# Grouped state-space mixer with gated normalisation, followed by a quantised feed-forward block

A Trainium2 kernel in raw Bass, and a series of changes to it. Each change is traced through the code, then its result is given.

The kernel normalises 1024 tokens, projects them, and runs a state-space mixer over 8 groups of 8 channel tiles, with a gated projection back to the residual after each group; a chunked feed-forward block then follows. The PE writes projections, exponent differences and outputs into PSUM banks, ScalarE takes exponentials and tanh, VectorE does the convolutions, masks and decay products, Pool does the gating and most of the squares, and the sync engine issues the loads. Ordering between engines is explicit: each producer raises a semaphore on completion and each consumer waits for a count. `Tally` turns a group, tile and event number into that count, with initial `sem_inc` calls standing for buffers that start free.

## The inputs

The reference program's inputs, by name, type and shape:

~~~text
L0_attn_x: float32 [4, 256, 512]
L0_attn_in_proj_w: float32 [18560, 512]
L0_attn_conv_w: float32 [10240, 1, 4]
L0_attn_conv_b: float32 [10240]
L0_attn_dt_bias: float32 [128]
L0_attn_A_log: float32 [128]
L0_attn_D: float32 [128]
L0_attn_norm_w: float32 [8192]
L0_attn_out_proj_w: float32 [512, 8192]
L0_ffn_w1: float32 [1792, 512]
L0_ffn_w1_scale: float32 [14, 4]
L0_ffn_w3: float32 [1792, 512]
L0_ffn_w3_scale: float32 [14, 4]
L0_ffn_w2: float32 [512, 1792]
L0_ffn_w2_scale: float32 [4, 14]
~~~

## The kernel

This version passes the check below. Parts that the changes do not touch are left out, as marked.

~~~python
from contextlib import ExitStack
import concourse.bass as bass
from concourse import mybir
F32 = mybir.dt.float32
F32R = mybir.dt.float32r
BF16 = mybir.dt.bfloat16
ALU = mybir.AluOpType
ACT = mybir.ActivationFunctionType
AX = mybir.AxisListType.X
P = 128
B, S, HID = 4, 256, 512
H, HD, N, G, K = 128, 64, 128, 8, 4
INTER = H * HD
TOK = B * S
HALF = TOK // 2
TT = TOK // P
KD = HID // P
TILES = INTER // P
TPG = TILES // G
PAR = K + 3
FF = 1792
FC = 256
NFC = FF // FC
QB = 128
FP8_MAX = 448.0
EPS = 1e-5
UNITS = 6
SLOT = [0, 1, 2, 3, 0, 1]
# ... lines 29 to 31 left out
    def at(self, g, j, n):
        return g * (TPG * self.step + self.win) + j * self.step + (self.start + n)
    def window(self, g, n):
        return g * (TPG * self.step + self.win) + (TPG * self.step + self.start + n)
# ... lines 36 to 52 left out
def mamba_ffn(nc, x, win, wdt, par, parbc, dt_bias, a_log, wout, w1, w3, w2, s1, s3, s2, out):
    rows_r = nc.dram_tensor("rows_r", (3, H, TOK), BF16, kind="Internal").ap()
    rows_l = nc.dram_tensor("rows_l", (3, B, H, 3, P), BF16, kind="Internal").ap()
    with ExitStack() as ctx:
        def sb(name, shape, dt=F32):
            return ctx.enter_context(nc.sbuf_tensor(name, shape, dt))
        def sem(name):
            return ctx.enter_context(nc.semaphore(name))
# ... lines 61 to 76 left out
        M = sb("M", [P, 4, HALF])
# ... lines 78 to 119 left out
        ht_lo = g_lo[:, :, 0:2, :]
        def bank(name):
            return ctx.enter_context(nc.psum_tensor(name, [P, HALF], F32))
        proj = [bank("proj0"), bank("proj1")]
        diff = [bank("diff0"), bank("diff1")]
        ybank = [bank("y0"), bank("y1")]
        trb = bank("trb")
        misc = bank("misc")
        xbank = proj + diff
        bc_banks = ((diff, proj), (proj, diff))
        s_x = [sem(f"x{t}_loaded") for t in range(TT)]
        s_par = sem("params_loaded")
        s_wdt = sem("wdt_loaded")
        s_ffs = sem("ffn_scales_loaded")
        s_const = sem("consts_made")
        s_wdt_split = sem("wdt_split")
        n1 = {k: sem(f"norm1_{k}") for k in ("var", "rstd", "x", "turned", "upper", "lower")}
        n2 = {k: sem(f"norm2_{k}") for k in ("var", "rstd", "x", "turned", "upper", "lower")}
        s_dve = sem("vector_chain")
# ... lines 139 to 143 left out
        s_dtt = sem("dt_transposed")
        s_dtv = sem("dt_biased")
        s_abs = sem("softplus_abs")
        s_th = sem("softplus_tanh")
# ... lines 148 to 163 left out
        ready = Tally(sem("proj_ready"), 8, 4, 4)
        taken = Tally(sem("proj_taken"), 8, 4, 4)
        tap = Tally(sem("tap_done"), 6, 2, 4)
        convs = Tally(sem("conv_inner"), 12, 4, 8)
        tanh = Tally(sem("tanh_done"), 8, 4, 4)
        silu = Tally(sem("silu_done"), 6, 2, 4)
        turned = Tally(sem("hs_transposed"), 0, 2)
        xdts = Tally(sem("xdt_done"), 1, 2)
        dready = Tally(sem("diff_ready"), 0, UNITS)
        dtaken = Tally(sem("diff_taken"), 2, UNITS)
        edone = Tally(sem("exp_done"), 0, 4)
        mdone = Tally(sem("decay_done"), 0, UNITS)
        yready = Tally(sem("y_ready"), 1, 3)
        ysum = Tally(sem("y_summed"), 2, 2)
        gdone = Tally(sem("gated_done"), 2, 2)
        sqs = Tally(sem("squares_done"), 0, 2)
        sacc = Tally(sem("squares_added"), 2, 2)
        woraw = Tally(sem("wo_raw_loaded"), 0, 16)
        woscaled = Tally(sem("wo_scaled"), 0, 1)
        wohi = Tally(sem("wo_upper"), 0, 1)
        wolo = Tally(sem("wo_lower"), 1, 1)
# ... lines 185 to 209 left out
        def halves(t, h):
            return t[:, h * HALF:(h + 1) * HALF]
        def per_batch(ap):
            return ap.rearrange("p (b s) -> p b s", b=2)
        @block.sync
        def _(sp):
            for t in range(TT):
                sp.dma_start(resid[:, t, :], x[t * P:(t + 1) * P, :]).then_inc(s_x[t], 16)
                if t == 1:
                    sp.dma_start(wdt_raw, wdt).then_inc(s_wdt, 16)
                    sp.dma_start(bias_bc, dt_bias.partition_broadcast(P)).then_inc(s_par, 16)
                    sp.dma_start(nega_bc, a_log.partition_broadcast(P)).then_inc(s_par, 16)
            sp.dma_start(par_sb[:, :, :], par).then_inc(s_par, 16)
            sp.dma_start(parbc_sb[:, :, :, :], parbc).then_inc(s_par, 16)
            def load_pair(n, before):
                for i in range(2):
                    if before is not None:
                        sp.wait_ge(split.sem, before + (i - 1))
                    sp.dma_start(w_raw[:, i, :], win[n, i, :, :]).then_inc(s_raw[i], 16)
            for n in range(3):
                load_pair(n, 2 * n if n else None)
            def load_rows(t, par_):
                sp.dma_start(row_r[0:3, par_, :, :], rows_r[:, bass.ds(2 * t, 2), :]).then_inc(s_rowq[par_], 16)
# ... lines 233 to 245 left out
            sp.wait_ge(s_rows, 16 * 12)
            sp.wait_ge(s_const, 13)
            load_rows(0, 0)
            def step(g, j, par_, nxt, nxt2):
                sp.wait_ge(wolo.sem, wolo.at(g, j, 0))
                sp.dma_start(wo_raw[:, :], wout[TPG * g + j, :, :]).then_inc(woraw.sem, 16)
                if nxt:
                    sp.wait_ge(dready.sem, dready.at(g, j, 1))
                    load_rows(TPG * g + j + 1, 1 - par_)
                if nxt2:
                    load_pair(9 * g + j + 3, split.at(g, j, 0))
            def window(g, nxt):
                if nxt:
                    load_pair(9 * g + 11, split.window(g, 0))
            over_tiles(sp, step, window)
            sp.wait_ge(yready.sem, yready.window(G - 1, 0))
            sp.wait_ge(mdone.sem, mdone.window(G - 1, 0))
            def load_ffn(c, first):
                for w, src in enumerate((w1, w3, w2)):
# ... lines 265 to 267 left out
                    sp.dma_start(f_raw[w], src[c, :, :]).then_inc(f_ld[w], 16)
            sp.dma_start(s1_sb[:, :, :, :], s1.partition_broadcast(P)).then_inc(s_ffs, 16)
            sp.dma_start(s3_sb[:, :, :, :], s3.partition_broadcast(P)).then_inc(s_ffs, 16)
            sp.dma_start(s2_sb[:, :, :, :], s2.partition_broadcast(P)).then_inc(s_ffs, 16)
            load_ffn(0, True)
            with sp.Fori(1, NFC) as c:
                load_ffn(c, False)
# ... lines 275 to 278 left out
        @block.gpsimd
        def _(pool):
            e = nc.gpsimd
            pool.sem_inc(gdone.sem, 2)
            pool.sem_inc(sacc.sem, 2)
            pool.sem_inc(glo.sem, 2)
            pool.sem_inc(wolo.sem, 1)
            e.memset(ident[:, :], 0.0).then_inc(s_const, 1)
            e.memset(upto[:, :], 1.0).then_inc(s_const, 1)
            e.memset(after, 1.0).then_inc(s_const, 1)
            e.memset(minus_half[:, :], -0.5).then_inc(s_const, 1)
            pool.wait_ge(s_const, 4)
            e.affine_select(out=ident[:, :], in_=ident[:, :], compare_op=ALU.not_equal, fill=1.0,
                            base=0, pattern=[[-1, P]], channel_multiplier=1).then_inc(s_const, 1)
            e.affine_select(out=upto[:, :], in_=upto[:, :], compare_op=ALU.is_ge, fill=0.0,
                            base=0, pattern=[[1, P]], channel_multiplier=-1).then_inc(s_const, 1)
            e.affine_select(out=after, in_=after, compare_op=ALU.is_gt, fill=0.0,
                            base=0, pattern=[[-1, P]], channel_multiplier=1).then_inc(s_const, 1)
            def roots(n, at, first, count):
                pool.wait_ge(n["var"], at)
                cols = slice(first, first + count)
                e.tensor_tensor(rstd[:, cols], rstd[:, cols], minus_half[:, cols], ALU.pow).then_inc(n["rstd"], 1)
            roots(n1, 1, 0, TT // 2)
            roots(n1, 2, TT // 2, TT // 2)
            e.memset(row_r[:, :, :, :], 0.0).then_inc(s_const, 1)
            e.memset(row_l[:, :, :, :], 0.0).then_inc(s_const, 1)
            pool.wait_ge(s_const, 9)
            e.memset(row_l[0:3, :, :, :], 1.0).then_inc(s_const, 1)
            columns = row_r[:, :, :, :].rearrange("p a h (b f) -> p (a h) b f", b=B)
            for k in range(3):
                pool.wait_ge(s_const, 10 + k)
                e.affine_select(out=columns, in_=columns, compare_op=ALU.not_equal, fill=1.0, base=-3 - 4 * k,
                                pattern=[[0, 4], [-1, B], [0, S]], channel_multiplier=1).then_inc(s_const, 1)
            e.memset(ones[:, :], 1.0).then_inc(s_const, 1)
            e.memset(sqacc[:, :], 0.0).then_inc(zeroed.sem, 1)
            pool.wait_ge(s_wdt_split, 1)
# ... lines 315 to 334 left out
            def step(g, j, par_, nxt, nxt2):
                if nxt2:
                    split_pair(par_, split.at(g, j, 0))
                pool.wait_ge(wohi.sem, wohi.at(g, j, 1))
                e.tensor_tensor(wo_lo[:, bass.ds(j, 1), :].rearrange("p a f -> p (a f)"), wo_raw[:, :],
                                wo_hi[:, bass.ds(j, 1), :].rearrange("p a f -> p (a f)").bitcast(F32),
                                ALU.subtract).then_inc(wolo.sem, 1)
                pool.wait_ge(ghi.sem, ghi.at(g, 0, 0))
                pool.wait_ge(glo.sem, glo.at(g, 0, 0))
                for h in range(2):
                    pool.wait_ge(ysum.sem, ysum.at(g, j, h + 1))
                    pool.wait_ge(taken.sem, taken.at(g, j, 0))
                    e.tensor_tensor(gated[:, bass.ds(j, 1), h * HALF:(h + 1) * HALF],
                                    hs[:, par_:par_ + 1, h * HALF:(h + 1) * HALF],
                                    gate[:, par_:par_ + 1, h * HALF:(h + 1) * HALF], ALU.mult)\
                        .then_inc(gdone.sem, 1)
                for h in range(2 if nxt else 0):
                    pool.wait_ge(gdone.sem, gdone.at(g, j, h + 1))
                    pool.wait_ge(sacc.sem, sacc.at(g, j, h - 1))
                    pool.sem_inc(s_held_p)
                    one = gated[:, bass.ds(j, 1), h * HALF:(h + 1) * HALF]
                    e.tensor_tensor(sq[:, h:h + 1, :], one, one, ALU.mult).then_inc(sqs.sem, 1)
                pool.wait_ge(zeroed.sem, zeroed.at(g, 0, 0))
                for h in range(2):
                    pool.wait_ge(sqs.sem, sqs.at(g, j, h + 1))
                    pool.wait_ge(sacc.sem, sacc.at(g, j, h - 1))
                    e.tensor_tensor(halves(sqacc, h), halves(sqacc, h), sq[:, h, :], ALU.add)\
                        .then_inc(sacc.sem, 1)
            def window(g, nxt):
                def lower(i):
                    t, kk = i // 2, i % 2
                    pool.wait_ge(ghi.sem, ghi.window(g, i + 1))
                    if i == 0:
                        pool.wait_ge(gdone.sem, gdone.window(g, 0))
                    pool.wait_ge(gused.sem, gused.window(g, i - 1))
                    e.tensor_tensor(g_lo[:, kk, :, :], gated[:, 4 * kk:4 * kk + 4, t * P:(t + 1) * P],
                                    g_hi[:, kk, :, :].bitcast(F32), ALU.subtract).then_inc(glo.sem, 1)
                for i in range(16):
                    lower(i)
                    if i == 3:
                        pool.wait_ge(rdone.sem, rdone.window(g, 1))
                        e.tensor_tensor(rg[:, :], rg[:, :], minus_half[:, :], ALU.pow).then_inc(rroot.sem, 1)
                    if i in (8, 10) and nxt:
                        split_piece(1, i // 10, split.window(g, 0))
                    if not nxt:
                        if i == 5:
                            pool.wait_ge(s_ffs, 48)
                        if i in (5, 9):
                            dequantise(0, i // 8)
                        if i in (7, 11):
                            ffn_lower(0, 0, i // 8)
                        if i >= 4 and i % 2 == 0:
                            roots(n2, i // 2 - 1, i // 2 - 2, 1)
                if not nxt:
                    for t in range(TT - 2, TT):
                        roots(n2, t + 1, t, 1)
            def dequantise(c, w):
# ... lines 392 to 396 left out
                else:
                    raw = f_raw[w].rearrange("p (k n f) -> p k n f", k=2, n=4)
                    scale = sc[:, bass.ds(c, 1), :, :].rearrange("p a k n -> p (a k) n")
                shape = list(raw.shape)
                e.tensor_tensor(raw, raw, scale.unsqueeze(3).broadcast_to(shape), ALU.mult).then_inc(f_deq, 1)
            def ffn_lower(c, par_, w):
                pool.wait_ge(f_hid, 3 * c + w + 1)
# ... lines 404 to 406 left out
            def chunk(c, par_, nxt):
                dequantise(c, 2)
                ffn_lower(c, par_, 2)
                for w in range(2 if nxt else 0):
                    dequantise(c + 1, w)
                    ffn_lower(c + 1, 1 - par_, w)
            over_chunks(pool, chunk)
        @block.scalar
        def _(act):
            e = nc.scalar
            act.sem_inc(dtaken.sem, 2)
            act.sem_inc(ghi.sem, 1)
            def x_upper(n, t):
                act.wait_ge(n["turned"], t + 1)
                e.copy(xhi[:, :, t * P:(t + 1) * P],
                       xbank[t % 4][:, :].rearrange("p (k f) -> p k f", k=KD)).then_inc(n["upper"], 1)
            def upper_pair(slot, n):
                for i in range(2):
                    act.wait_ge(s_raw[i], 16 * n + 16)
                    e.copy(w_hi[:, slot, i, :], w_raw[:, i, :]).then_inc(upper.sem, 1)
# ... lines 427 to 431 left out
            upper_pair(1, 1)
            act.wait_ge(s_par, 64)
            e.activation(nega_bc, nega_bc, ACT.Exp).then_inc(s_expa, 1)
            for h in range(2):
                act.wait_ge(s_dtp, h + 1)
# ... lines 437 to 445 left out
            def tile_weights(t):
                return lambda k: par_sb[:, bass.ds(t, 1), k:k + 1].rearrange("p a b -> p (a b)")
            def bc_weights(g, i):
                return lambda k: parbc_sb[:, bass.ds(g, 1), i, k:k + 1].rearrange("p a b -> p (a b)")
            def hs_tanh(dst, h, ntaken):
                act.wait_ge(taken.sem, ntaken)
                e.activation(halves(dst, h), v[:, h, :], ACT.Tanh).then_inc(tanh.sem, 1)
            def gate_tanh(dst, h, nready):
                act.wait_ge(ready.sem, nready)
                e.activation(halves(dst, h), proj[h][:, :], ACT.Tanh, scale=0.5).then_inc(tanh.sem, 1)
            w = tile_weights(0)
            tap3(0, w, 1, None)
            tap3(1, w, 2, None)
            act.wait_ge(s_dtv, 2)
            e.activation(dte, dtv, ACT.Abs).then_inc(s_abs, 1)
            act.wait_ge(s_abs, 1)
            e.activation(dtq, dte, ACT.Tanh, scale=0.5).then_inc(s_th, 1)
            act.wait_ge(s_th, 1)
            e.activation(dte, dte, ACT.Exp, scale=-1.0).then_inc(s_exp, 1)
            hs_tanh(hs[:, 0, :], 0, 1)
            hs_tanh(hs[:, 0, :], 1, 2)
# ... lines 467 to 470 left out
            def bc_tile(g, i, r0, k0, s0):
                w = bc_weights(g, i)
                for h in range(2):
                    tap3(h, w, r0 + 2 * i + h + 1, s0 + 2 * i + h - 1, bc_banks[1][i])
                for h in range(2):
                    hs_tanh(bc[:, i, :], h, k0 + 2 * i + h + 1)
# ... lines 477 to 480 left out
            for h in range(2):
                e.copy(halves(acum, h), ybank[h][:, :]).then_inc(s_cumread, 1)
            e.copy(rev, misc[:, :]).then_inc(s_cumread, 1)
            act.wait_ge(s_cumread, 3)
            e.copy(r_part[:, 0, :], acum).then_inc(s_part[0], 1)
# ... lines 486 to 488 left out
            act.wait_ge(s_part[0], 2)
            e.activation(neg_part[:, 0, :], r_part[:, 0, :], ACT.Copy, scale=-1.0).then_inc(s_part[0], 1)
            act.wait_ge(s_rest, 1)
            e.copy(r_part[:, 1, :], rem).then_inc(s_part[1], 1)
# ... lines 493 to 497 left out
            act.wait_ge(s_part[1], 2)
            e.activation(neg_part[:, 1, :], r_part[:, 1, :], ACT.Copy, scale=-1.0).then_inc(s_part[1], 1)
            hs_tanh(bc[:, 1, :], 0, 7)
            act.wait_ge(s_part[2], 2)
            e.activation(neg_part[:, 2, :], r_part[:, 2, :], ACT.Copy, scale=-1.0).then_inc(s_part[2], 1)
            hs_tanh(bc[:, 1, :], 1, 8)
            upper_pair(1, 2)
            def step(g, j, par_, nxt, nxt2):
                def decay(q):
                    act.wait_ge(dready.sem, dready.at(g, j, q + 1))
                    e.activation(M[:, SLOT[q], :], diff[q % 2][:, :], ACT.Exp).then_inc(dtaken.sem, 1)
                def decays(q):
                    for n in (q, q + 1):
                        act.wait_ge(dready.sem, dready.at(g, j, n + 1))
                        if n == q:
                            act.wait_ge(yready.sem, yready.at(g, j, 0 if q == 0 else 1))
                        e.activation(M[:, SLOT[n], :], diff[n % 2][:, :], ACT.Relu, scale=-1.0)\
                            .then_inc(dtaken.sem, 1)
                    for n in (q, q + 1):
                        act.wait_ge(dtaken.sem, dtaken.at(g, j, n + 1))
                        e.activation(M[:, SLOT[n], :], M[:, SLOT[n], :], ACT.Exp, scale=-1.0)\
                            .then_inc(edone.sem, 1)
                decays(0)
                w = tile_weights(TPG * g + j + 1)
                if nxt:
                    tap3(0, w, ready.at(g, j, 1), silu.at(g, j, -1))
                decay(2)
                decay(3)
                if nxt:
                    tap3(1, w, ready.at(g, j, 2), silu.at(g, j, 0))
                    act.wait_ge(gdone.sem, gdone.at(g, j, 0))
                    hs_tanh(hs[:, 1 - par_, :], 0, taken.at(g, j, 1))
                if nxt2:
                    act.wait_ge(ready.sem, ready.at(g, j, 0))
                    upper_pair(par_, 9 * g + j + 3)
                decays(4)
                if nxt:
                    hs_tanh(hs[:, 1 - par_, :], 1, taken.at(g, j, 2))
                    gate_tanh(gate[:, 1 - par_, :], 0, ready.at(g, j, 3))
                act.wait_ge(woraw.sem, woraw.at(g, j, 16))
                act.wait_ge(gused.sem, gused.at(g, 0, 0))
                e.activation(wo_raw[:, :], wo_raw[:, :], ACT.Copy,
                             scale=par_sb[:, bass.ds(TPG * g + j, 1), K + 2:K + 3].rearrange("p a b -> p (a b)"))\
                    .then_inc(woscaled.sem, 1)
                if nxt:
                    gate_tanh(gate[:, 1 - par_, :], 1, ready.at(g, j, 4))
                act.wait_ge(woscaled.sem, woscaled.at(g, j, 1))
                e.copy(wo_hi[:, bass.ds(j, 1), :].rearrange("p a f -> p (a f)"), wo_raw[:, :])\
                    .then_inc(wohi.sem, 1)
                if not nxt:
                    for h in range(2):
                        act.wait_ge(gdone.sem, gdone.at(g, j, h + 1))
                        act.wait_ge(sacc.sem, sacc.at(g, j, h - 1))
                        e.activation(sq[:, h:h + 1, :], gated[:, bass.ds(j, 1), h * HALF:(h + 1) * HALF],
                                     ACT.Square).then_inc(sqs.sem, 1)
            def window(g, nxt):
                def g_upper(i):
                    t, kk = i // 2, i % 2
                    if i == 0:
                        act.wait_ge(gdone.sem, gdone.window(g, 0))
                    act.wait_ge(gused.sem, gused.window(g, i - 1))
                    act.wait_ge(glo.sem, glo.window(g, i - 1))
                    e.copy(g_hi[:, kk, :, :], gated[:, 4 * kk:4 * kk + 4, t * P:(t + 1) * P]).then_inc(ghi.sem, 1)
                if nxt:
                    act.wait_ge(yready.sem, yready.window(g, 0))
                    bc_tile(g + 1, 0, ready.window(g, 0), taken.window(g, 0), silu.window(g, 0))
                g_upper(0)
                g_upper(1)
                if nxt:
                    bc_tile(g + 1, 1, ready.window(g, 0), taken.window(g, 0), silu.window(g, 0))
                for i in range(2, 16):
                    g_upper(i)
                    if i == 7 and nxt:
                        upper_pair(1, 9 * g + 11)
                    if not nxt:
                        if i in (6, 10):
                            weights_upper(0, 0, i // 8)
                        if i >= 7 and i % 2:
                            x_upper(n2, (i - 7) // 2)
                if not nxt:
                    for t in range(TT - 3, TT):
                        x_upper(n2, t)
# ... lines 580 to 586 left out
            def tanh_half(c, t):
                act.wait_ge(f_gu, TT * c + t + 1)
                act.wait_ge(f_guf, TT * c + t + 1)
                e.activation(fh[:, t % 2, :], proj[t % 2][:, 0:FC], ACT.Tanh, scale=0.5).then_inc(f_th, 1)
            tanh_half(0, 0)
            def chunk(c, par_, nxt):
# ... lines 593 to 609 left out
        def _(pe):
# ... lines 611 to 615 left out
            CUM_AFTER = 6
# ... lines 617 to 620 left out
            def turn_x(n, t, src):
# ... lines 622 to 626 left out
                mm.then_inc(n["turned"], 1)
            pe.wait_ge(s_const, 7)
            for t in range(TT):
                turn_x(n1, t, xn[:, t % 2, :])
# ... lines 631 to 652 left out
            first_unit(0)
            dt_turned = (trb, misc)
            for h in range(2):
                pe.wait_ge(s_dtc, h + 1)
# ... lines 657 to 660 left out
            for n in range(1, CUM_AFTER + 1):
                first_unit(n)
            pe.wait_ge(s_dta, 1)
            for c in range(TT):
                mm = e.matmul(ybank[c // 4][:, (c % 4) * P:(c % 4 + 1) * P], dta[:, c * P:(c + 1) * P],
                              upto[:, :], start=True, stop=True)
            mm.then_inc(s_cum, 1)
            for b in range(B):
                mm = e.matmul(misc[:, b * P:(b + 1) * P], dta[:, 2 * b * P:(2 * b + 1) * P],
                              after, start=True, stop=True)
            mm.then_inc(s_cum, 1)
            for n in range(CUM_AFTER + 1, 8):
                first_unit(n)
            def cbs(nsilu):
                pe.wait_ge(silu.sem, nsilu)
                for b in range(B):
                    first, second = 2 * b * P, (2 * b + 1) * P
                    cols = slice(b * P, (b + 1) * P)
                    e.matmul(diff[0][:, cols], bc[:, 0, first:first + P], bc[:, 1, first:first + P], start=True, stop=True)
                    e.matmul(diff[1][:, cols], bc[:, 0, first:first + P], bc[:, 1, second:second + P], start=True, stop=True)
                    mm = e.matmul(misc[:, cols], bc[:, 0, second:second + P], bc[:, 1, second:second + P], start=True, stop=True)
                mm.then_inc(cbr.sem, 1)
            pe.wait_ge(s_cumread, 3)
            cbs(6)
            def step(g, j, par_, nxt, nxt2):
                t = hs[:, par_, :]
                def turn(h):
                    pe.wait_ge(silu.sem, silu.at(g, j, h - 1) if par_ else silu.at(g, j, 0))
                    pe.wait_ge(xdts.sem, xdts.at(g, j, h))
                    for c in range(4):
                        mm = e.transpose(trb[:, c * P:(c + 1) * P],
                                         t[:, h * HALF + c * P:h * HALF + (c + 1) * P], ident[:, :])
                    mm.then_inc(turned.sem, 1)
                def exponents(q):
                    kind, head = q // 2, q % 2
                    pe.wait_ge(dtaken.sem, dtaken.at(g, j, q - 1))
                    at_l = row_r[:, par_, head, :].rearrange("p (b z l) -> p z b l", b=B, z=2)[:, int(kind > 0), :, :]
                    e.matmul(diff[q % 2][:, :].rearrange("p (b l) -> p b l", b=B),
                             row_l[:, par_, head, kind * P:(kind + 1) * P], at_l,
                             start=True, stop=True).then_inc(dready.sem, 1)
                def unit(n):
                    project(1 - par_, n // 2, n % 2, split.at(g, j, n // 2 - 1), taken.at(g, j, n - 1))
                def y_first():
                    pe.wait_ge(mdone.sem, mdone.at(g, j, 2))
                    pe.wait_ge(xdts.sem, xdts.at(g, j, 2))
                    pe.wait_ge(ysum.sem, ysum.at(g, j, 0))
                    pe.wait_ge(oadded.sem, oadded.at(g, 0, 0))
                    for b in range(B):
                        for head in range(2):
                            mm = e.matmul(ybank[b // 2][head * HD:(head + 1) * HD, (b % 2) * S:(b % 2) * S + P],
                                          xdt[:, 2 * b, head * HD:(head + 1) * HD],
                                          M[:, SLOT[head], b * P:(b + 1) * P], start=True, stop=True)
                    mm.then_inc(yready.sem, 1)
                def y_second():
                    pe.wait_ge(mdone.sem, mdone.at(g, j, 6))
                    for b in range(B):
                        for part in range(2):
# ... lines 718 to 723 left out
                        if b % 2:
                            mm.then_inc(yready.sem, 1)
                turn(0)
                pe.wait_ge(s_rowq[par_], (TPG * 32) * g + 32 * j + (64 - 32 * par_))
# ... lines 728 to 739 left out
                exponents(5)
                if nxt:
                    unit(2)
                    unit(3)
                y_second()
            def window(g, nxt):
                if nxt:
                    for n in range(4):
                        if n == 2:
                            pe.wait_ge(dtaken.sem, dtaken.window(g, 0))
                        project(1, n // 2, n % 2, split.window(g, n // 2 - 1), taken.window(g, min(n - 1, 0)),
                                bc_banks[1][n // 2])
                pe.wait_ge(s_const, 14)
                pe.wait_ge(sacc.sem, sacc.window(g, 0))
                for t in range(TT):
                    mm = e.matmul(misc[:, t:t + 1], sqacc[:, t * P:(t + 1) * P], ones[:, :], start=True, stop=True)
                mm.then_inc(varr.sem, 1)
                pe.wait_ge(wolo.sem, wolo.window(g, 0))
                pe.wait_ge(ysum.sem, ysum.window(g, 0))
                for i in range(16):
                    t, kk = i // 2, i % 2
                    pe.wait_ge(glo.sem, glo.window(g, i + 1))
                    if kk == 0 and t >= 2:
                        pe.wait_ge(oadded.sem, oadded.window(g, t - 1))
                    for k in range(4):
                        first, last = kk == 0 and k == 0, kk == 1 and k == 3
                        kt = 4 * kk + k
                        o = ybank[t % 2][:, :]
                        e.matmul(o, g_hi[:, kk, k, :], wo_hi[:, kt, :], start=first, stop=False)
                        e.matmul(o, g_hi[:, kk, k, :], wo_lo[:, kt, :], start=False, stop=False)
                        mm = e.matmul(o, g_lo[:, kk, k, :], wo_hi[:, kt, :], start=False, stop=last)
                    mm.then_inc(gused.sem, 1)
                    if i == 9 and nxt:
                        pe.wait_ge(rdone.sem, rdone.window(g, 1))
                        cbs(silu.window(g, 4))
                    if not nxt and kk and t >= 2:
                        turn_x(n2, t - 2, hs[:, t % 2, 0:HID])
                if not nxt:
                    for t in range(TT - 2, TT):
                        turn_x(n2, t, hs[:, t % 2, 0:HID])
# ... lines 780 to 792 left out
            def chunk(c, par_, nxt):
# ... lines 794 to 802 left out
                for t in range(TT):
# ... lines 804 to 811 left out
                    for k in range(2):
                        mm = e.transpose(diff[t % 2][:, k * P:(k + 1) * P], fh[:, 2 + t % 2, k * P:(k + 1) * P], ident[:, :])
                    mm.then_inc(f_tr, 1)
                down(TT - 1)
            over_chunks(pe, chunk)
        @block.vector
        def _(dve):
            e = nc.vector
            links = [0]
            def link(ins):
                ins.then_inc(s_dve, 1)
                links[0] += 1
                dve.wait_ge(s_dve, links[0])
            dve.sem_inc(xdts.sem, 1)
            dve.sem_inc(ysum.sem, 2)
            dve.sem_inc(oadded.sem, 2)
            dve.sem_inc(f_guf, 2)
            dve.sem_inc(f_htl, 2)
            dve.sem_inc(f_acc, 2)
            def moments(t):
                link(e.bn_stats(stats[:, t % 2, :], resid[:, t, :]))
                e.bn_aggr(mv[:, t, :], stats[:, t % 2, :]).then_inc(s_mv, 1)
            def variances(n, nmv, first, count):
                dve.wait_ge(s_mv, nmv)
                cols = slice(first, first + count)
                e.tensor_scalar(rstd[:, cols], mv[:, cols, 1:2].rearrange("p t a -> p (t a)"), EPS, None, ALU.add)\
                    .then_inc(n["var"], 1)
            def normalise(dst, t):
                return e.tensor_scalar(dst, resid[:, t, :], mv[:, t, 0:1], rstd[:, t:t + 1],
                                       ALU.subtract, ALU.mult)
            def x_lower(n, t):
                dve.wait_ge(n["upper"], t + 1)
# ... lines 844 to 860 left out
            x_lower(n1, TT - 1)
            dve.wait_ge(s_par, 64)
            e.tensor_scalar(par_sb[:, :, 0:K + 1], par_sb[:, :, 0:K + 1], 0.5, None, ALU.mult).then_inc(s_halved, 1)
            e.tensor_scalar(parbc_sb[:, :, :, :], parbc_sb[:, :, :, :], 0.5, None, ALU.mult).then_inc(s_halved, 1)
            def conv_rest(h, weights, ntap, nconv, between=(), banks=proj):
                dve.wait_ge(tap.sem, ntap)
                dst, src = per_batch(v[:, h, :]), per_batch(banks[h][:, :])
                for d in range(1, K):
                    if d > 1:
                        dve.wait_ge(convs.sem, nconv + (d - 1))
                    e.scalar_tensor_tensor(dst[:, :, d:S], src[:, :, 0:S - d], weights(K - 1 - d),
                                           dst[:, :, d:S], ALU.mult, ALU.add)\
                        .then_inc(taken.sem if d == K - 1 else convs.sem, 1)
                    if d <= len(between):
                        between[d - 1]()
            def tile_weights(t):
                return lambda k: par_sb[:, bass.ds(t, 1), k:k + 1].rearrange("p a b -> p (a b)")
# ... lines 878 to 883 left out
            def gate_silu(dst, h, ntanh):
                dve.wait_ge(tanh.sem, ntanh)
                e.scalar_tensor_tensor(halves(dst, h), halves(dst, h), 1.0, proj[h][:, :], ALU.add, ALU.mult)\
                    .then_inc(taken.sem, 1)
            def bc_tile(g, i, t0, c0, k0, banks):
                w = bc_weights(g, i)
                for h in range(2):
                    conv_rest(h, w, t0 + 2 * i + h + 1, c0 + 4 * i + 2 * h, banks=banks)
                for h in range(2):
                    hs_silu(bc[:, i, :], h, k0 + 2 * i + h + 1)
            w = tile_weights(0)
            conv_rest(0, w, 1, 0)
            dt_turned = (trb, misc)
            for h in range(2):
                dve.wait_ge(s_dtt, h + 1)
                e.tensor_tensor(halves(dtv, h).rearrange("p (t f) -> p t f", t=4),
                                dt_turned[h][:, :].rearrange("p (t f) -> p t f", t=4),
                                bias_bc.unsqueeze(1).broadcast_to([P, 4, H]), ALU.add).then_inc(s_dtv, 1)
            conv_rest(1, w, 2, 2)
            dve.wait_ge(s_exp, 1)
            e.tensor_scalar(dtu, dte, 1.0, None, ALU.add).then_inc(s_u, 1)
            hs_silu(hs[:, 0, :], 0, 1)
            hs_silu(hs[:, 0, :], 1, 2)
            gate_silu(gate[:, 0, :], 0, 3)
            dve.wait_ge(s_u, 1)
            link(e.scalar_tensor_tensor(dte, dtu, -1.0, dte, ALU.add, ALU.subtract))
            link(e.scalar_tensor_tensor(dtq, dtq, 1.0, dte, ALU.add, ALU.mult))
            dve.wait_ge(s_ln, 1)
            link(e.scalar_tensor_tensor(dtq, dtq, -0.5, dtl, ALU.mult, ALU.add))
            link(e.scalar_tensor_tensor(dtq, dtv, 0.0, dtq, ALU.max, ALU.add))
            dt_flat = dt[:, :, :].rearrange("p t f -> p (t f)")
            link(e.tensor_scalar(dt_flat, dtq, 100.0, 0.0, ALU.min, ALU.max))
            dve.wait_ge(s_expa, 1)
            e.scalar_tensor_tensor(dta.rearrange("p (t f) -> p t f", t=TT), dt[:, :, :], -1.0,
                                   nega_bc.unsqueeze(1).broadcast_to([P, TT, H]), ALU.mult, ALU.mult)\
                .then_inc(s_dta, 1)
            gate_silu(gate[:, 0, :], 1, 4)
            bc_tile(0, 0, 2, 4, 4, bc_banks[0][0])
            bc_tile(0, 1, 2, 4, 4, bc_banks[0][1])
            def cbs_kept(ncb):
                dve.wait_ge(cbr.sem, ncb)
                mask = upto[:, :].unsqueeze(1).broadcast_to([P, B, P])
                for kind, src in enumerate((diff[0], diff[1], misc)):
                    if kind == 1:
                        ins = e.tensor_copy(cb[:, kind, :], src[:, :])
                    else:
                        ins = e.tensor_tensor(cb[:, kind, :].rearrange("p (b f) -> p b f", b=B),
                                              src[:, :].rearrange("p (b f) -> p b f", b=B), mask, ALU.mult)
                    ins.then_inc(cbd.sem, 1)
            cbs_kept(1)
            def step(g, j, par_, nxt, nxt2):
                t = TPG * g + j
                y = hs[:, par_, :]
                def times_dt(h):
                    dve.wait_ge(turned.sem, turned.at(g, j, h + 1))
                    if h == 0:
                        dve.wait_ge(yready.sem, yready.at(g, j, 0))
                    src = trb[:, :].rearrange("p (c a f) -> p c a f", c=4, a=2)
                    dst = xdt[:, 4 * h:4 * h + 4, :].rearrange("p c (a f) -> p c a f", a=2)
                    scale = dt[:, 4 * h:4 * h + 4, bass.ds(2 * t, 2)].unsqueeze(3).broadcast_to([P, 4, 2, HD])
                    e.tensor_tensor(dst, src, scale, ALU.mult).then_inc(xdts.sem, 1)
                def weigh(q):
                    if q // 2 == 1:
                        dve.wait_ge(dtaken.sem, dtaken.at(g, j, q + 1))
                    else:
                        dve.wait_ge(edone.sem, edone.at(g, j, q + 1 if q < 2 else q - 1))
                    if q == 0:
                        dve.wait_ge(cbd.sem, cbd.at(g, 0, 0))
                    e.tensor_tensor(M[:, SLOT[q], :], M[:, SLOT[q], :], cb[:, q // 2, :], ALU.mult)\
                        .then_inc(mdone.sem, 1)
                w = tile_weights(t + 1)
                times_dt(0)
                weigh(0)
                weigh(1)
                times_dt(1)
                if nxt:
                    conv_rest(0, w, tap.at(g, j, 1), convs.at(g, j, 0),
                              (lambda: weigh(2), lambda: weigh(3)))
                    conv_rest(1, w, tap.at(g, j, 2), convs.at(g, j, 2),
                              (lambda: hs_silu(hs[:, 1 - par_, :], 0, tanh.at(g, j, 1)),))
                else:
                    weigh(2)
                    weigh(3)
                weigh(4)
                weigh(5)
                if nxt:
                    hs_silu(hs[:, 1 - par_, :], 1, tanh.at(g, j, 2))
                    gate_silu(gate[:, 1 - par_, :], 0, tanh.at(g, j, 3))
                    gate_silu(gate[:, 1 - par_, :], 1, tanh.at(g, j, 4))
                own = tile_weights(t)
                for h in range(2):
                    dve.wait_ge(yready.sem, yready.at(g, j, h + 2))
                    e.scalar_tensor_tensor(halves(y, h), halves(y, h), own(K + 1), ybank[h][:, :],
                                           ALU.mult, ALU.add).then_inc(ysum.sem, 1)
            def window(g, nxt):
                if nxt:
                    for i in range(2):
                        bc_tile(g + 1, i, tap.window(g, 0), convs.window(g, 0), tanh.window(g, 0),
                                bc_banks[1][i])
                dve.wait_ge(varr.sem, varr.window(g, 1))
                e.tensor_scalar(rg[:, :], misc[:, 0:TT], 1.0 / (4 * TPG * P), EPS, ALU.mult, ALU.add)\
                    .then_inc(rdone.sem, 1)
                e.memset(sqacc[:, :], 0.0).then_inc(zeroed.sem, 1)
                dve.wait_ge(rroot.sem, rroot.window(g, 1))
                e.tensor_scalar(rg[:, :], rg[:, :], 0.5, None, ALU.mult).then_inc(rdone.sem, 1)
                dve.wait_ge(rdone.sem, rdone.window(g, 2))
                for t in range(TT):
                    dve.wait_ge(gused.sem, gused.window(g, 2 * t + 2))
                    dve.wait_ge(oadded.sem, oadded.window(g, t - 1))
                    e.scalar_tensor_tensor(resid[:, t, :], ybank[t % 2][:, :], rg[:, t:t + 1], resid[:, t, :],
                                           ALU.mult, ALU.add).then_inc(oadded.sem, 1)
                    if t == 3 and nxt:
                        cbs_kept(cbr.window(g, 1))
                    if not nxt:
                        dve.wait_ge(oadded.sem, oadded.window(g, t + 1))
                        moments(t)
                        variances(n2, TT + t + 1, t, 1)
                        if t == 0:
                            dve.wait_ge(gdone.sem, gdone.window(g, 0))
                        else:
                            second_norm(t - 1)
                        if t >= 3:
                            x_lower(n2, t - 3)
                if not nxt:
                    second_norm(TT - 1)
                    for t in range(TT - 3, TT):
                        x_lower(n2, t)
# ... lines 1011 to 1028 left out
            CHAIN = 5
# ... lines 1030 to 1046 left out
            def chunk(c, par_, nxt):
# ... lines 1048 to 1051 left out
                def add_y(t):
                    dve.wait_ge(f_y, TT * c + t + 3)
                    dve.wait_ge(f_acc, TT * c + t + 2)
                    e.tensor_tensor(resid[:, t, :], resid[:, t, :], ybank[t % 2][:, :], ALU.add).then_inc(f_acc, 1)
                for t in range(TT):
                    h_lower(t)
# ... lines 1058 to 1065 left out
def kernel(**inputs):
# ... lines 1067 to 1098 left out
    for name, val in ordered.items():
        val = _np.ascontiguousarray(val)
        arrays[f"in_{name}"] = val
        args.append(nc.dram_tensor(f"in_{name}", val.shape, _mybir.dt.from_np(val.dtype), kind="ExternalInput").ap())
    args.append(nc.dram_tensor("out_0", (TOK, HID), _mybir.dt.float32, kind="ExternalOutput").ap())
# ... lines 1104 to 1107 left out
~~~

## The check

Each version is built for the chip and then run in the instruction-level simulator with its race detector on. The run must end, and the outputs must be finite and agree with the reference within bounds. A version can fail by a data race (a PSUM bank conflict among them), a semaphore race, a deadlock, NaN or inf, wrong values, a read of memory that it has not written, or a refusal by the build. The simulator fills memory that was never written with NaN and refuses most reads of bytes that still belong to an earlier tile.

## Change 1, to the kernel above

~~~diff
--- before.py
+++ after.py
@@ -749,7 +749,7 @@
                             pe.wait_ge(dtaken.sem, dtaken.window(g, 0))
                         project(1, n // 2, n % 2, split.window(g, n // 2 - 1), taken.window(g, min(n - 1, 0)),
                                 bc_banks[1][n // 2])
-                pe.wait_ge(s_const, 14)
+                pe.wait_ge(s_const, 10)
                 pe.wait_ge(sacc.sem, sacc.window(g, 0))
                 for t in range(TT):
                     mm = e.matmul(misc[:, t:t + 1], sqacc[:, t * P:(t + 1) * P], ones[:, :], start=True, stop=True)
@@ -898,7 +898,7 @@
                 dve.wait_ge(s_dtt, h + 1)
                 e.tensor_tensor(halves(dtv, h).rearrange("p (t f) -> p t f", t=4),
                                 dt_turned[h][:, :].rearrange("p (t f) -> p t f", t=4),
-                                bias_bc.unsqueeze(1).broadcast_to([P, 4, H]), ALU.add).then_inc(s_dtv, 1)
+                                bias_bc[:, :].unsqueeze(1).broadcast_to([P, 4, H]), ALU.add).then_inc(s_dtv, 1)
             conv_rest(1, w, 2, 2)
             dve.wait_ge(s_exp, 1)
             e.tensor_scalar(dtu, dte, 1.0, None, ALU.add).then_inc(s_u, 1)
@@ -915,7 +915,7 @@
             link(e.tensor_scalar(dt_flat, dtq, 100.0, 0.0, ALU.min, ALU.max))
             dve.wait_ge(s_expa, 1)
             e.scalar_tensor_tensor(dta.rearrange("p (t f) -> p t f", t=TT), dt[:, :, :], -1.0,
-                                   nega_bc.unsqueeze(1).broadcast_to([P, TT, H]), ALU.mult, ALU.mult)\
+                                   nega_bc[:, :].unsqueeze(1).broadcast_to([P, TT, H]), ALU.mult, ALU.mult)\
                 .then_inc(s_dta, 1)
             gate_silu(gate[:, 0, :], 1, 4)
             bc_tile(0, 0, 2, 4, 4, bc_banks[0][0])
~~~

The change lowers the count of `s_const` that the PE awaits before the `ones` matmuls in `window` from 14 to 10, and indexes `bias_bc` and `nega_bc` with `[:, :]` before `unsqueeze`. Two things are to be checked: whether the memset of `ones` is complete before those matmuls read it, and whether `bias_bc[:, :]` and `nega_bc[:, :]` name the same elements as the bare names.

Pool raises `s_const` fourteen times: four memsets, three selects, the memsets of `row_r`, `row_l` and `row_l[0:3, :, :, :]`, three more selects, and last `e.memset(ones[:, :], 1.0)`. A count of 10 therefore precedes the write of `ones`. The PE's next line is `pe.wait_ge(sacc.sem, sacc.window(g, 0))`, which is 18 for g = 0: two from `pool.sem_inc(sacc.sem, 2)` and two additions into `sqacc` in each of eight tiles. Those additions stand behind the memset of `ones` on Pool. The Trainium skill (GPSIMD Engine Reference) has each core finish its share of one instruction before the next, and completion needs all eight cores. At 18 every core has written `ones`.

`bias_bc` and `nega_bc` take `unsqueeze` directly and are loaded from `partition_broadcast(P)`, P rows of H values. `[:, :]` keeps both dimensions whole, so `unsqueeze(1)` still yields [P, 1, H] for the broadcasts to [P, 4, H] and [P, TT, H]. The same elements are read, still behind `dve.wait_ge(s_par, 64)`, which covers all four loads.

Verdict: it passes the check.

Result: the version passed the check.

## Change 2, to the kernel above

This one passes the check and is taken as given; later changes start from it.

~~~diff
--- before.py
+++ after.py
@@ -126,6 +126,7 @@
         trb = bank("trb")
         misc = bank("misc")
         xbank = proj + diff
+        dbank = diff + [misc]
         bc_banks = ((diff, proj), (proj, diff))
         s_x = [sem(f"x{t}_loaded") for t in range(TT)]
         s_par = sem("params_loaded")
@@ -170,9 +171,9 @@
         turned = Tally(sem("hs_transposed"), 0, 2)
         xdts = Tally(sem("xdt_done"), 1, 2)
         dready = Tally(sem("diff_ready"), 0, UNITS)
-        dtaken = Tally(sem("diff_taken"), 2, UNITS)
-        edone = Tally(sem("exp_done"), 0, 4)
-        mdone = Tally(sem("decay_done"), 0, UNITS)
+        dbound = Tally(sem("diff_bounded"), 0, 4)
+        edone = Tally(sem("exp_done"), 0, UNITS)
+        mdone = Tally(sem("decay_done"), 3, UNITS)
         yready = Tally(sem("y_ready"), 1, 3)
         ysum = Tally(sem("y_summed"), 2, 2)
         gdone = Tally(sem("gated_done"), 2, 2)
@@ -414,7 +415,6 @@
         @block.scalar
         def _(act):
             e = nc.scalar
-            act.sem_inc(dtaken.sem, 2)
             act.sem_inc(ghi.sem, 1)
             def x_upper(n, t):
                 act.wait_ge(n["turned"], t + 1)
@@ -505,17 +505,15 @@
             def step(g, j, par_, nxt, nxt2):
                 def decay(q):
                     act.wait_ge(dready.sem, dready.at(g, j, q + 1))
-                    e.activation(M[:, SLOT[q], :], diff[q % 2][:, :], ACT.Exp).then_inc(dtaken.sem, 1)
+                    e.activation(dbank[q % 3][:, :], dbank[q % 3][:, :], ACT.Exp).then_inc(edone.sem, 1)
                 def decays(q):
                     for n in (q, q + 1):
                         act.wait_ge(dready.sem, dready.at(g, j, n + 1))
-                        if n == q:
-                            act.wait_ge(yready.sem, yready.at(g, j, 0 if q == 0 else 1))
-                        e.activation(M[:, SLOT[n], :], diff[n % 2][:, :], ACT.Relu, scale=-1.0)\
-                            .then_inc(dtaken.sem, 1)
+                        e.activation(dbank[n % 3][:, :], dbank[n % 3][:, :], ACT.Relu, scale=-1.0)\
+                            .then_inc(dbound.sem, 1)
                     for n in (q, q + 1):
-                        act.wait_ge(dtaken.sem, dtaken.at(g, j, n + 1))
-                        e.activation(M[:, SLOT[n], :], M[:, SLOT[n], :], ACT.Exp, scale=-1.0)\
+                        act.wait_ge(dbound.sem, dbound.at(g, j, n + 1 if q == 0 else n - 1))
+                        e.activation(dbank[n % 3][:, :], dbank[n % 3][:, :], ACT.Exp, scale=-1.0)\
                             .then_inc(edone.sem, 1)
                 decays(0)
                 w = tile_weights(TPG * g + j + 1)
@@ -693,9 +691,9 @@
                     mm.then_inc(turned.sem, 1)
                 def exponents(q):
                     kind, head = q // 2, q % 2
-                    pe.wait_ge(dtaken.sem, dtaken.at(g, j, q - 1))
+                    pe.wait_ge(mdone.sem, mdone.at(g, j, q - 2))
                     at_l = row_r[:, par_, head, :].rearrange("p (b z l) -> p z b l", b=B, z=2)[:, int(kind > 0), :, :]
-                    e.matmul(diff[q % 2][:, :].rearrange("p (b l) -> p b l", b=B),
+                    e.matmul(dbank[q % 3][:, :].rearrange("p (b l) -> p b l", b=B),
                              row_l[:, par_, head, kind * P:(kind + 1) * P], at_l,
                              start=True, stop=True).then_inc(dready.sem, 1)
                 def unit(n):
@@ -746,7 +744,7 @@
                 if nxt:
                     for n in range(4):
                         if n == 2:
-                            pe.wait_ge(dtaken.sem, dtaken.window(g, 0))
+                            pe.wait_ge(mdone.sem, mdone.window(g, 0))
                         project(1, n // 2, n % 2, split.window(g, n // 2 - 1), taken.window(g, min(n - 1, 0)),
                                 bc_banks[1][n // 2])
                 pe.wait_ge(s_const, 14)
@@ -822,6 +820,7 @@
                 ins.then_inc(s_dve, 1)
                 links[0] += 1
                 dve.wait_ge(s_dve, links[0])
+            dve.sem_inc(mdone.sem, 3)
             dve.sem_inc(xdts.sem, 1)
             dve.sem_inc(ysum.sem, 2)
             dve.sem_inc(oadded.sem, 2)
@@ -943,13 +942,12 @@
                     scale = dt[:, 4 * h:4 * h + 4, bass.ds(2 * t, 2)].unsqueeze(3).broadcast_to([P, 4, 2, HD])
                     e.tensor_tensor(dst, src, scale, ALU.mult).then_inc(xdts.sem, 1)
                 def weigh(q):
-                    if q // 2 == 1:
-                        dve.wait_ge(dtaken.sem, dtaken.at(g, j, q + 1))
-                    else:
-                        dve.wait_ge(edone.sem, edone.at(g, j, q + 1 if q < 2 else q - 1))
+                    dve.wait_ge(edone.sem, edone.at(g, j, q + 1))
                     if q == 0:
                         dve.wait_ge(cbd.sem, cbd.at(g, 0, 0))
-                    e.tensor_tensor(M[:, SLOT[q], :], M[:, SLOT[q], :], cb[:, q // 2, :], ALU.mult)\
+                    if q == 4:
+                        dve.wait_ge(yready.sem, yready.at(g, j, 1))
+                    e.tensor_tensor(M[:, SLOT[q], :], dbank[q % 3][:, :], cb[:, q // 2, :], ALU.mult)\
                         .then_inc(mdone.sem, 1)
                 w = tile_weights(t + 1)
                 times_dt(0)
~~~

## Change 3, on top of change 2

~~~diff
--- before.py
+++ after.py
@@ -897,7 +897,7 @@
                 dve.wait_ge(s_dtt, h + 1)
                 e.tensor_tensor(halves(dtv, h).rearrange("p (t f) -> p t f", t=4),
                                 dt_turned[h][:, :].rearrange("p (t f) -> p t f", t=4),
-                                bias_bc.unsqueeze(1).broadcast_to([P, 4, H]), ALU.add).then_inc(s_dtv, 1)
+                                bias_bc[:, :].unsqueeze(1).broadcast_to([P, 4, H]), ALU.add).then_inc(s_dtv, 1)
             conv_rest(1, w, 2, 2)
             dve.wait_ge(s_exp, 1)
             e.tensor_scalar(dtu, dte, 1.0, None, ALU.add).then_inc(s_u, 1)
@@ -914,7 +914,7 @@
             link(e.tensor_scalar(dt_flat, dtq, 100.0, 0.0, ALU.min, ALU.max))
             dve.wait_ge(s_expa, 1)
             e.scalar_tensor_tensor(dta.rearrange("p (t f) -> p t f", t=TT), dt[:, :, :], -1.0,
-                                   nega_bc.unsqueeze(1).broadcast_to([P, TT, H]), ALU.mult, ALU.mult)\
+                                   nega_bc[:, :].unsqueeze(1).broadcast_to([P, TT, H]), ALU.mult, ALU.mult)\
                 .then_inc(s_dta, 1)
             gate_silu(gate[:, 0, :], 1, 4)
             bc_tile(0, 0, 2, 4, 4, bc_banks[0][0])
@@ -947,8 +947,8 @@
                         dve.wait_ge(cbd.sem, cbd.at(g, 0, 0))
                     if q == 4:
                         dve.wait_ge(yready.sem, yready.at(g, j, 1))
-                    e.tensor_tensor(M[:, SLOT[q], :], dbank[q % 3][:, :], cb[:, q // 2, :], ALU.mult)\
-                        .then_inc(mdone.sem, 1)
+                    e.scalar_tensor_tensor(M[:, SLOT[q], :], diff[q % 2][:, :], 1.0, cb[:, q // 2, :],
+                                           ALU.min, ALU.mult).then_inc(mdone.sem, 1)
                 w = tile_weights(t + 1)
                 times_dt(0)
                 weigh(0)
~~~

The change makes `weigh` read `diff[q % 2]` through a `scalar_tensor_tensor` that takes a minimum with 1.0 before multiplying by `cb`, and indexes `bias_bc` and `nega_bc` with `[:, :]`. Two things are to be checked: whether `bias_bc[:, :]` and `nega_bc[:, :]` keep the shape that `unsqueeze` needs, and whether the bank `weigh(q)` reads holds the exponential of unit `q`.

`bias_bc` and `nega_bc` are loaded from `partition_broadcast(P)`, P rows of H values. `[:, :]` keeps both dimensions whole, and `unsqueeze(1)` still gives [P, 1, H] for the two broadcasts. This place holds.

`exponents(q)` writes `dbank[q % 3]` with `dbank = diff + [misc]`, and ScalarE exponentiates in that same bank. `weigh(q)` now reads `diff[q % 2]`. For q = 0 and 1 both name the same bank. For q = 2 the exponential is in `misc`, while `weigh(2)` reads `diff[0]`.

`diff[0]` goes next to unit 3, since 3 % 3 = 0. In tile 0, `exponents(3)` waits for `mdone` at 4: three initial increments and `weigh(0)`. `weigh(2)` waits for `edone` at 3, raised by units 0, 1 and 2. Neither count covers the other instruction, so the PE's write and VectorE's read of `diff[0]` are unordered. The Trainium skill (PSUM) calls two engines on one bank and quadrant at once a collision. The operand is also the wrong unit's, but the race is met first, at the read itself, before any value reaches an output.

Verdict: it fails with a data race.

Result: the version failed with a data race.

~~~text
PsumBankConflict: PSUM bank conflict (core 0): DVE READ(diff0) and the earlier PE WRITE(diff0) both use PSUM bank 2, partitions 0-31, and nothing orders them: the earlier instruction is PE instruction #208 and engine DVE is only synchronized with PE instructions through #207. Two engines may not access one 2048-byte PSUM bank within the same 32-partition quadrant at the same time, reads included and whether or not their bytes overlap (here partitions 0-127 on PE and 0-127 on DVE): the bank is one single-ported RAM per partition and the hardware does not arbitrate. On trn2 the NEFF runs to completion and NRT reports TRAINIUM_NC_ERROR_TYPE_PSUM_COLLISION (NRT_EXEC_COMPLETED_WITH_ERR, code 1004), a colliding read can return corrupted data and a colliding Activation or DVE write is mostly dropped; measured for every pairing of a PE write, an Activation read or write and a DVE read or write in one block, clean across quadrants and across banks. Order the two with a semaphore wait, or put them on different banks. (neuron-cc's scheduler fences such pairs, in a pass concourse does not run; Tile serializes the accesses to each PSUM bank.)
[cut]
~~~

## Change 4, on top of change 2

~~~diff
--- before.py
+++ after.py
@@ -528,7 +528,8 @@
                 if nxt2:
                     act.wait_ge(ready.sem, ready.at(g, j, 0))
                     upper_pair(par_, 9 * g + j + 3)
-                decays(4)
+                decay(4)
+                decay(5)
                 if nxt:
                     hs_tanh(hs[:, 1 - par_, :], 1, taken.at(g, j, 2))
                     gate_tanh(gate[:, 1 - par_, :], 0, ready.at(g, j, 3))
~~~

The change replaces `decays(4)` in the scalar engine's `step` with `decay(4)` and `decay(5)`, so units 4 and 5 get one `Exp` each without the Relu pass. Two things are to be checked: whether the product of that `Exp` and `cb` in `weigh` is finite and correct where `cb` is masked, and whether the increments of `dbound` still match the counts that `decays(0)` awaits.

`decays(4)` applied `ACT.Relu, scale=-1.0` and then `ACT.Exp, scale=-1.0`, the exponential of the smaller of the difference and 0. `decay(4)` takes `ACT.Exp` of the difference itself, in `dbank[4 % 3]`, which is `diff[1]`. Units 4 and 5 pair positions of one 128-long chunk, along which `acum` falls because `dta` is dt times minus exp(a_log). Where l < s the difference is positive. dt is capped only at 100, and 0.7 per position over 127 positions passes 88.7, where an fp32 exponential overflows. `decay(4)` leaves inf in `diff[1]`, and `weigh(4)` multiplies those entries by the zeros that `upto` put in `cb[:, 2, :]`, which gives NaN in `M`.

`dbound` is `Tally(sem("diff_bounded"), 0, 4)`, four per tile, but only the two Relus of `decays(0)` now raise it. Tile 0 awaits 1 and 2, both reached. Tile 1 awaits 5 with the count at 4, so ScalarE stops there. The inf is met first: tile 0's `decay(4)` stands ahead of that wait on the ScalarE queue.

Verdict: it produces NaN or inf.

Result: the version produced NaN or inf.

~~~text
NonfiniteError: dt.float32@diff1_set:[[512, 128], [1, 512]]_acted has 9200 nonfinite elements, 14.0380859375%
~~~
